# A change to a kernel

A Trainium2 kernel in raw Bass. Each change is traced through the code before it is run; then its result is given, and at the end why.

## The inputs

The reference program's inputs, by name, type and shape:

~~~text
x: float32 [4, 512, 256]
ctx_1024: float32 [4, 64, 256]
L0_attn_w_q: float32 [256, 256]
L0_attn_w_k: float32 [256, 256]
L0_attn_w_v: float32 [256, 256]
L0_attn_w_o: float32 [256, 256]
L0_xattn_wq: float32 [256, 256]
L0_xattn_bq: float32 [256]
L0_xattn_wk: float32 [256, 256]
L0_xattn_bk: float32 [256]
L0_xattn_wv: float32 [256, 256]
L0_xattn_bv: float32 [256]
L0_xattn_wo: float32 [256, 256]
L0_xattn_bo: float32 [256]
L0_ffn_router_w: float32 [8, 256]
L0_ffn_w1: float32 [8, 1024, 256]
L0_ffn_w2: float32 [8, 256, 1024]
~~~

## The kernel

This version passes the check below. Parts that the changes do not touch are left out, as marked.

~~~python
from contextlib import ExitStack
import concourse.bass as bass
from concourse import mybir
F32 = mybir.dt.float32
BF16 = mybir.dt.bfloat16
I32 = mybir.dt.int32
U32 = mybir.dt.uint32
ALU = mybir.AluOpType
ACT = mybir.ActivationFunctionType
AX = mybir.AxisListType
P = 128
NB, S, D = 4, 512, 256
H, HD = 16, 16
SC = 64
T = NB * S
NT = T // P
QT = S // P
KD = D // P
NE, FF = 8, 1024
KF = FF // P
HG = 4
NU = H // HG
VW = 32
SCALE = HD ** -0.5
EPS = 1e-5
Q_PART = (0, 0, 1, 1, 0, 2)
K_PART = (0, 1, 0, 1, 2, 0)
ROWS = HD * len(Q_PART)
MROWS = ROWS + 3
M3W = 96
CAP = T // P
NSLOT = (2 * T) // P + NE - 1
PAD_BLOCK = NE * CAP
NO_TOKEN = 2 * T
def decoder_layer(nc, x, xT, ctxT, wqT, wkT, wvT, woT, xwq, xbq, xwk, xbk, xwv, xbv, xwo, xbo,
                  rwT, w1T, w2T, out, dbg=None):
    ctx = ExitStack()
    KB = 1024
    BASE = 16512
    R_CONST = BASE
    R_Q = R_CONST + 11 * KB + 768
    R_K = R_Q + 64 * KB
    R_V = R_K + 64 * KB
    R_O = R_V + 16 * KB
    R_P = R_O + 32 * KB
    R_END = R_P + 20 * KB
    assert R_END <= nc.sbuf_usable_end, (R_END, nc.sbuf_usable_end)
    place = {}
    def sb(name, cols, dt, region, rows=P):
        width = cols * (2 if dt == BF16 else 4)
        at = place.get(region, region)
        place[region] = at + (width + 31) // 32 * 32
        return nc.alloc_sbuf_tensor_at(name, [rows, cols], dt, offset=at)
    def sem(name):
        return ctx.enter_context(nc.semaphore(name))
    def ds(start, n):
        return slice(start, start + n) if isinstance(start, int) else bass.ds(start, n)
    identf = sb("identf", P, F32, R_CONST)
    identb = sb("identb", P, BF16, R_CONST)
    onesrc = sb("onesrc", 512, BF16, R_CONST, 3)
    one = sb("one", 1, F32, R_CONST)
    ahead = sb("ahead", 3, F32, R_CONST)
    halves = sb("halves", NT, F32, R_CONST)
    ltri = sb("ltri", P, BF16, R_CONST)
    onesb = sb("onesb", P, BF16, R_CONST)
# ... lines 66 to 69 left out
    pad_meta = sb("pad_meta", 2 * (PAD_BLOCK + 1), F32, R_CONST)
    meta = [sb(f"meta{k}", 2 * NT, F32, R_CONST) for k in range(2)]
    lg = sb("lg", QT * NE, F32, R_CONST)
    pr = sb("pr", QT * NE, F32, R_CONST)
    rmx = sb("rmx", QT, F32, R_CONST)
    rsum = sb("rsum", QT, F32, R_CONST)
    same = sb("same", QT * NE, F32, R_CONST)
    falling = sb("falling", NE, F32, R_CONST)
    first = sb("first", QT, F32, R_CONST)
    top = sb("top", 2 * QT * NE, F32, R_CONST)
    sel = sb("sel", QT * NE, BF16, R_CONST)
    more = sb("more", NE, F32, R_CONST)
    base = sb("base", NE, BF16, R_CONST)
    pos = sb("pos", QT * NE, F32, R_CONST)
    prod = sb("prod", 2 * QT * NE, F32, R_CONST)
    slot = sb("slot", 2 * QT, U32, R_CONST)
    cnt = sb("cnt", NE, F32, R_CONST, 1)
    ntile = sb("ntile", NE, F32, R_CONST, 1)
    spare = sb("spare", NE, F32, R_CONST, 1)
    ends = sb("ends", NE, F32, R_CONST, 1)
    wide = sb("wide", NSLOT * NE, F32, R_CONST, 1)
    wide2 = sb("wide2", NSLOT * NE, F32, R_CONST, 1)
    planf = [sb(f"planf{i}", NSLOT, F32, R_CONST, 1) for i in range(3)]
    plan = [sb(f"plan{i}", NSLOT, I32, R_CONST, 1) for i in range(2)]
    nmx = [sb(f"nmx{i}", HG * QT, F32, R_CONST) for i in range(2)]
    mres = [sb(f"mres{i}", HG * QT, F32, R_CONST) for i in range(2)]
    m3 = [sb(f"m3_{i}", M3W, BF16, R_CONST) for i in range(2)]
    mT = [sb(f"mT{i}", P, BF16, R_CONST, 3 * HG * QT) for i in range(2)]
    assert place[R_CONST] <= R_Q
    qst = sb("qst", NB * H * S, BF16, R_Q, MROWS)
    kst = sb("kst", NB * H * S, BF16, R_K, MROWS)
    vall = sb("vall", NT * D, F32, R_V)
    parts = [sb(f"parts{i}", KD * 3 * S, BF16, R_O) for i in range(2)]
    tmp = [sb(f"tmp{i}", KD * S, F32, R_O) for i in range(2)]
# ... lines 104 to 113 left out
    place[R_V] = R_V
    xr = sb("xr", NT * D, F32, R_V)
    place[R_P] = R_P
    wo_s = sb("wo_s", wn, F32, R_P)
# ... lines 118 to 128 left out
    X_REG = R_K
# ... lines 130 to 143 left out
    Y_REG = R_K + 48 * KB
# ... lines 145 to 154 left out
    EW = KD * FF + KF * D
# ... lines 156 to 160 left out
    xt = [sb(f"xt{i}", D, F32, R_O) for i in range(2)]
# ... lines 162 to 168 left out
    ps = ctx.enter_context(nc.psum_tensor("ps", [P, 8, 512], F32))
    scr = [nc.dram_tensor(f"scr{n}", [NB, D, 3, S], BF16).ap() for n in "qk"]
    scr2 = nc.dram_tensor("scr_q2", [NB, D, 3, S], BF16).ap()
    scrk2 = nc.dram_tensor("scr_k2", [D, 3, NB * SC], BF16).ap()
    x2d = nc.dram_tensor("x2d", [T, D], F32).ap()
    acc = nc.dram_tensor("acc", [T, D], F32).ap()
    metas = nc.dram_tensor("metas", [(PAD_BLOCK + 1) * P, 2], F32).ap()
# ... lines 176 to 189 left out
    s_rec = [sem(f"sum_inverse_{n}") for n in range(2)]
    s_on = [sem(f"o_normed_{n}") for n in range(2)]
    s_tp2 = [sem(f"o_back_{n}") for n in range(2)]
    s_o2 = [sem(f"o_copied_{n}") for n in range(2)]
# ... lines 194 to 215 left out
    s_exp2 = sem("probs2_ready")
    s_pv2 = sem("pv2_done")
    s_oev2 = sem("o2_ready")
    s_xb = sem("bias_added")
    s_x2 = [sem("x2_stored"), sem("acc_stored")]
    s_lg = sem("logits_ready")
    s_lgc = sem("logits_copied")
    s_rx = sem("router_exp_ready")
    s_rt = sem("routing_step")
    s_sel = sem("selection_ready")
    s_pos = sem("positions_ready")
    s_slot = sem("slots_ready")
    s_disp = sem("metas_scattered")
    s_cum = sem("counts_ready")
    s_cnt = sem("count_matmul_ready")
    s_plan = sem("plan_step")
    s_planned = sem("plan_ready")
    s_we = sem("expert_weights_loaded")
    s_mt = [sem(f"meta_loaded_{n}") for n in range(4)]
    s_g = [sem(f"x_gathered_{n}") for n in range(2)]
    s_tpx = sem("tile_x_turned")
    s_xtT = sem("tile_x_copied")
    s_mm1 = sem("hidden_ready")
    s_h = sem("gelu_ready")
    s_tph = sem("hidden_turned")
# ... lines 241 to 246 left out
    s_fv = sem("final_var_eps")
    s_xt0 = sem("gather_buffers_cleared")
    s_fr = sem("final_rstd_ready")
    s_fn = sem("final_normed")
# ... lines 251 to 273 left out
    def bank(n, k=1):
        return ps[:, n:n + k, :].rearrange("p a b -> p (a b)")
    FILLED = 13
    LG_STEP, SEL_STEP, POS_STEP, RT = 2, 17, 18, 21
    block = ctx.enter_context(nc.Block())
    def max_tile(w, k):
        return k if isinstance(w, int) and w == 0 else 9 * w - 1 + k + k // 4
    def max_turned(w, last=False):
        return 9 * w + (8 if last else 12)
    def tile_slot(j, k, first=False):
        return 2 * (k % 2 if first else (j + 1 + k + k // 4) % 2)
    def proj_bank(b, which):
        return 4 + 2 * ((3 * b + which) % 2)
    def max2_rows(queue, b):
        queue.wait_ge(s_m2c, b + 1)
        for hh in range(2):
            for r in range(3):
                queue.dma_start(qst[ROWS + r:ROWS + r + 1, ds(b * H * S + hh * H * S // 2, H * S // 2)]
                             .rearrange("p (a t) -> p a t", t=P),
                             mT2[8 * QT * r:8 * QT * (r + 1), hh * P:(hh + 1) * P]).then_inc(s_m2l, 16)
    @block.sync
    def _(sp):
# ... lines 296 to 303 left out
        sp.wait_ge(s_pad, 1)
        sp.dma_start(metas.rearrange("(p a) c -> p (a c)", p=P), pad_meta[:, :]).then_inc(s_padded, 16)
        def make_stacks(b):
            for qk in range(2):
                sp.wait_ge(s_p3, 2 * b + qk + 1)
                sp.dma_start(scr[qk][ds(b, 1)].rearrange("b (m p) r t -> p (b m) (r t)", p=P),
                             parts[qk][:, :].rearrange("p (m a) -> p m a", m=KD)).then_inc(s_st[qk], 16)
            sp.wait_ge(s_stack, 192 * b)
            for qk, stack, part in ((0, qst, Q_PART), (1, kst, K_PART)):
                sp.wait_ge(s_st[qk], 16 * (b + 1))
                for g, r in enumerate(part):
                    sp.dma_start(stack[HD * g:HD * g + HD, ds(b * H * S, H * S)].rearrange("d (h t) -> d h t", h=H),
                                 scr[qk][ds(b, 1), :, r].rearrange("b (h d) t -> d (b h) t", d=HD)).then_inc(s_stack, 16)
        def max_rows(w, j, last=False):
            sp.wait_ge(s_mfree, max_turned(w, last) + 1)
            for r in range(3):
                sp.dma_start(qst[ROWS + r:ROWS + r + 1, ds(w * HG * S, HG * S)].rearrange("p (a t) -> p a t", t=P),
                             mT[j % 2][HG * QT * r:HG * QT * (r + 1), :]).then_inc(s_mrow[j % 2], 16)
# ... lines 322 to 357 left out
        def load_expert(e):
            if e > 0:
                sp.wait_ge(s_we, 32 * e)
            sp.dma_start(wexp[:, ds(e * EW, KD * FF)].rearrange("p (k f) -> p k f", k=KD),
                         w1T[ds(e, 1)].rearrange("e (k p) f -> p (e k) f", p=P)).then_inc(s_we, 16)
            sp.dma_start(wexp[:, ds(e * EW + KD * FF, KF * D)].rearrange("p (k n) -> p k n", k=KF),
                         w2T[ds(e, 1)].rearrange("e (k p) n -> p (e k) n", p=P)).then_inc(s_we, 16)
        for b in range(NB - 1):
            max2_rows(sp, b + 1)
            sp.wait_ge(s_pv2, QT * (b + 1))
            load_expert(b)
        sp.wait_ge(s_pv2, QT * NB)
        for e in range(NB - 1, NE - 1):
            load_expert(e)
        sp.wait_ge(s_pos, NB)
        sp.wait_ge(s_x2[0], 16 * NB)
        sp.wait_ge(s_x2[1], 16 * NB)
        load_expert(NE - 1)
        sp.wait_ge(s_planned, 1)
        sp.wait_ge(s_disp, 16 * 2 * NT)
        def load_meta(t, j):
            row = sp.value_load(plan[1][0:1, ds(t, 1)], min_val=0, max_val=PAD_BLOCK * P)
            sp.dma_start(mt[j][:, :], metas[ds(row, P), :]).then_inc(s_mt[j], 16)
        for t in range(4):
            load_meta(t, t)
        with sp.Fori(0, NSLOT // 4 - 1) as i:
            for j in range(4):
                sp.wait_ge(s_sc, 16 * (4 * i + j + 1))
                load_meta(4 * i + j + 4, j)
        for t in range(NSLOT // 4 * 4, NSLOT):
            sp.wait_ge(s_sc, 16 * (t - 3))
            load_meta(t, t % 4)
# ... lines 390 to 399 left out
    def _(pool):
        pool.memset(identf[:, :], 0.0).then_inc(s_ident, 1)
        pool.memset(onesrc[:, :], 1.0).then_inc(s_const, 1)
        pool.memset(one[:, :], 1.0).then_inc(s_const, 1)
        pool.memset(ahead[:, 0:1], 0.0).then_inc(s_oev, 1)
        pool.memset(ahead[:, 1:2], 0.0).then_inc(s_oev2, 1)
        pool.memset(ahead[:, 2:3], 0.0).then_inc(s_mrow[1], 16)
        pool.wait_ge(s_ident, 1)
        pool.wait_ge(s_const, 2)
# ... lines 409 to 414 left out
        def copy(to, of):
            v = one[0:of.shape[0], :]
            for _ in of.shape[2:]:
                v = v.unsqueeze(1)
            return pool.tensor_tensor(to, of, v.to_broadcast(list(of.shape)), ALU.mult)
# ... lines 420 to 422 left out
        def split_rest(b):
            for qk in range(2):
                t_v = tmp[qk][:, :].rearrange("p (m t) -> p m t", m=KD)
                p_v = parts[qk][:, :].rearrange("p (m r t) -> p m r t", m=KD, r=3)
                pool.wait_ge(s_r1, 2 * b + qk + 1)
                copy(p_v[:, :, 1, :], t_v).then_inc(s_p2, 1)
                pool.wait_ge(s_p2, 2 * b + qk + 1)
                pool.tensor_tensor(p_v[:, :, 2, :], t_v, p_v[:, :, 1, :], ALU.subtract).then_inc(s_p3, 1)
        for par in range(2):
            pool.memset(vu[par][:, :], 1.0).then_inc(s_vu, 1)
        def v_unit(u, b, j):
            pool.wait_ge(s_vu, u + 2)
            if isinstance(u, int) and u < 2:
                pass
            else:
                pool.wait_ge(s_pv, 4 * u - 4)
            copy(
                vu[j % 2][:, :].rearrange("p (t h c) -> p t h c", t=QT, h=HG)[:, :, :, 0:HD],
                vall[:, ds(b * QT * D, QT * D)].rearrange("p (t n) -> p t n", t=QT)[:, :, HG * HD * j:HG * HD * (j + 1)]
                .rearrange("p t (h d) -> p t h d", h=HG)).then_inc(s_vu, 1)
        def max_parts(w, j):
            pool.wait_ge(s_mfree, max_tile(w, 7) + 1)
            mx, rs, out3 = nmx[j % 2], mres[j % 2], m3[j % 2][:, 0:3 * HG * QT].rearrange("p (r a) -> p r a", r=3)
            if not (isinstance(w, int) and w < 2):
                pool.wait_ge(s_mready, max_turned(w - 2) + 1)
            copy(out3[:, 0, :], mx[:, :]).then_inc(s_msplit, 1)
            pool.wait_ge(s_msplit, 3 * w + 1)
            pool.tensor_tensor(rs[:, :], mx[:, :], out3[:, 0, :], ALU.subtract).then_inc(s_msplit, 1)
            pool.wait_ge(s_msplit, 3 * w + 2)
            copy(out3[:, 1, :], rs[:, :]).then_inc(s_msplit, 1)
            pool.wait_ge(s_msplit, 3 * w + 3)
            pool.tensor_tensor(out3[:, 2, :], rs[:, :], out3[:, 1, :], ALU.subtract).then_inc(s_m3, 1)
# ... lines 455 to 470 left out
        def fill(ins):
            filled[0] += 1
            ins.then_inc(s_fill, 1)
# ... lines 474 to 482 left out
        for m, step, n, start in ((first_row, T, NE, 0), (steps, P, CAP, 0), (numbers, 1, NSLOT, 0), (falling, -1, NE, NE)):
            fill(pool.iota(m[:, :], [[step, n]], base=start, channel_multiplier=0, allow_small_or_imprecise_dtypes=True))
        for k in range(2):
            fill(pool.iota(meta[k][:, :].bitcast(I32).rearrange("p (n c) -> p n c", c=2)[:, :, 0], [[P, NT]],
                           base=0, channel_multiplier=1))
        assert filled[0] == FILLED
        def rstd_of(ph, b):
            pool.wait_ge(s_mv[ph], QT * (b + 1))
            pool.tensor_scalar(ve[:, :], mv[:, :].rearrange("p (t c) -> p t c", c=2)[:, :, 1], EPS, None, ALU.add).then_inc(s_ve[ph], 1)
            pool.wait_ge(s_ve[ph], b + 1)
            pool.tensor_tensor(rstd[:, :], ve[:, :], halves[:, 0:QT], ALU.pow).then_inc(s_rstd[ph], 1)
        def split_q2(b):
            pool.wait_ge(s_q2c[2], b + 1)
            p_v = parts2[:, :].rearrange("p (m r t) -> p m r t", m=KD, r=3)
            pool.tensor_tensor(p_v[:, :, 2, :], q2t[:, :].rearrange("p (m t) -> p m t", m=KD), p_v[:, :, 1, :],
                               ALU.subtract).then_inc(s_q2c[3], 1)
# ... lines 499 to 515 left out
        def v2_batch(b):
            pool.wait_ge(s_pv2, QT * b)
            copy(v2u[0:SC, :].rearrange("p (h c) -> p h c", c=VW)[:, :, 0:HD],
                             v2all[:, ds(b * D, D)].rearrange("p (h d) -> p h d", d=HD)).then_inc(s_v2u, 1)
        def add_bias(b):
            v = xr[:, ds(b * QT * D, QT * D)].rearrange("p (t n) -> p t n", t=QT)
            pool.tensor_tensor(v, v, bo_s[:, :].unsqueeze(1).to_broadcast([P, QT, D]), ALU.add).then_inc(s_xb, 1)
        pool.wait_ge(s_v2, 1)
        pool.wait_ge(s_v2u, 10)
        pool.wait_ge(s_late, 16 * 11)
        pool.wait_ge(s_tp3[0], 2 * NB)
        v2_batch(0)
        add_bias(0)
        with pool.Fori(1, NB) as b:
            v2_batch(b)
            add_bias(b)
        pool.wait_ge(s_padded, 16)
        def scatter_metas(b, k):
            pool.wait_ge(s_slot, b + 1)
            for t in range(QT):
                pool.indirect_dma_start(metas, bass.IndirectOffsetOnAxis(slot[:, k * QT + t:k * QT + t + 1], 0),
                                        meta[k][:, 2 * (QT * b + t):2 * (QT * b + t + 1)], None).then_inc(s_disp, 16)
        for b in range(NB + 2):
            if b >= 2:
                scatter_metas(b - 2, 0)
            if b < NB:
                rstd_of(1, b)
            if b >= 2:
                scatter_metas(b - 2, 1)
        nothing, last_row = pool.alloc_register("nothing"), pool.alloc_register("last_row")
        pool.reg_mov(nothing, 0)
        def checked():
            pool.reg_add(last_row, nothing, T - 1)
            return dict(bounds_check=last_row, oob_is_err=False)
        def gather(t, j, turn):
            pool.wait_ge(s_mt[j % 4], 16 * (turn + 1))
            if not (isinstance(t, int) and t < 2):
                pool.wait_ge(s_tpx, t - 1)
            pool.indirect_dma_start(xt[j % 2][:, :], None, x2d,
                                    bass.IndirectOffsetOnAxis(mt[j % 4][:, 0:1].bitcast(U32), 0),
                                    **checked()).then_inc(s_g[j % 2], 16)
        def scatter(t, j):
            pool.wait_ge(s_yw, t + 1)
            pool.wait_ge(s_sc, 16 * t)
            pool.indirect_dma_start(acc, bass.IndirectOffsetOnAxis(mt[j % 4][:, 0:1].bitcast(U32), 0),
                                    yw[j % 2][:, :], None, **checked(),
                                    compute_op=ALU.add).then_inc(s_sc, 16)
        pool.wait_ge(s_on[1], NT)
        for i in range(2):
            pool.memset(xt[i][:, :], 0.0).then_inc(s_xt0, 1)
        pool.wait_ge(s_xt0, 2)
        pool.wait_ge(s_x2[0], 16 * NB)
        pool.wait_ge(s_x2[1], 16 * NB)
        for t in range(3):
            gather(t, t, 0)
        for t in range(4):
            gather(t + 3, t + 3, (t + 3) // 4)
            scatter(t, t)
        with pool.Fori(1, NSLOT // 4) as i:
            for j in range(4):
                gather(4 * i + j + 3, j + 3, i + (j + 3) // 4)
                scatter(4 * i + j, j)
# ... lines 578 to 581 left out
        for b in range(NB):
            sl = slice(QT * b, QT * (b + 1))
            pool.wait_ge(s_fs, 2 * QT * (b + 1))
            pool.tensor_scalar(fve[:, sl], fmv[:, :].rearrange("p (t c) -> p t c", c=2)[:, sl, 1], EPS, None, ALU.add).then_inc(s_fv, 1)
            pool.wait_ge(s_fv, b + 1)
            pool.tensor_tensor(frs[:, sl], fve[:, sl], halves[:, 0:QT], ALU.pow).then_inc(s_fr, 1)
    @block.scalar
    def _(act):
        for b in range(NB):
            for qk in range(2):
                act.wait_ge(s_proj, 3 * b + qk + 1)
                act.wait_ge(s_st[qk], 16 * b)
                act.activation(parts[qk][:, :].rearrange("p (m r t) -> p m r t", m=KD, r=3)[:, :, 0, :],
                               ps[:, proj_bank(b, qk):proj_bank(b, qk) + 2, :], ACT.Copy, scale=SCALE if qk == 0 else 1.0).then_inc(s_p1, 1)
            act.wait_ge(s_proj, 3 * b + 3)
            act.activation(vall[:, ds(b * QT * D, QT * D)], bank(proj_bank(b, 2), 2), ACT.Copy).then_inc(s_vev, 1)
        def exps(u):
            for n in range(HG * QT):
                act.wait_ge(s_e, HG * QT * u + n + 1)
                if n % HG == 0 and not (isinstance(u, int) and 4 * u + n // HG < 2):
                    act.wait_ge(s_pv, 4 * u + n // HG - 1)
                act.activation(probs[n % 8][:, :], ps[:, 4 + n % 3, :], ACT.Exp).then_inc(s_exp, 1)
# ... lines 604 to 607 left out
        def copy_o2(ph, n):
            act.wait_ge(s_tp2[ph], n + 1)
            act.activation(o2[n % 2][:, :], ps[:, 2 + n % 2, 0:D], ACT.Copy).then_inc(s_o2[ph], 1)
        def copy_xT(ph, b, pair):
            act.wait_ge(s_tp3[ph], 2 * b + pair + 1)
            act.activation(xTs[:, :].rearrange("p (k t) -> p k t", k=KD)[:, :, 2 * P * pair:2 * P * (pair + 1)],
                           ps[:, 6, :].rearrange("p (k t) -> p k t", k=KD), ACT.Copy).then_inc(s_xTs[ph], 1)
# ... lines 615 to 628 left out
        def q2_out(b, m):
            act.wait_ge(s_q2, 2 * b + m + 1)
            act.wait_ge(s_q2c[3], b)
            act.activation(q2t[:, m * S:(m + 1) * S], ps[:, 7 - m, :], ACT.Identity, bias=bq4_s[:, m:m + 1],
                           scale=SCALE).then_inc(s_q2t, 1)
        def q2_part1(b):
            act.wait_ge(s_q2t, 2 * b + 2)
            act.wait_ge(s_q2st, 16 * b)
            act.activation(q_v[:, :, 0, :], q2t_v, ACT.Copy).then_inc(s_q2c[0], 1)
        def q2_part2(b):
            act.wait_ge(s_q2c[1], b + 1)
            act.activation(q_v[:, :, 1, :], q2t_v, ACT.Copy).then_inc(s_q2c[2], 1)
# ... lines 641 to 663 left out
        def exps2(b):
            for h in range(H):
                act.wait_ge(s_e2, H * b + h + 1)
                if h % HG == 0 and not (isinstance(b, int) and h < 8):
                    act.wait_ge(s_pv2, NU * b + h // HG - 1)
                act.activation(probs2[h % 8][0:SC, :], ps[0:SC, 4 + h % 2, :], ACT.Exp).then_inc(s_exp2, 1)
# ... lines 670 to 673 left out
        def store_x2(b):
            for k, dst in enumerate((x2d, acc)):
                act.dma_start(dst.rearrange("(n p) d -> p n d", p=P)[:, QT * b:QT * (b + 1), :],
                              x_v[:, QT * b:QT * (b + 1), :]).then_inc(s_x2[k], 16)
# ... lines 678 to 681 left out
                copy_o2(1, QT * b)
            if b > 0:
                copy_xT(1, b - 1, 1)
                store_x2(b - 1)
            for t in range(1, QT - 1):
                if b < NB:
                    copy_o2(1, QT * b + t)
            if b < NB:
                copy_o2(1, QT * b + QT - 1)
            if b > 0:
                act.wait_ge(s_rt, RT * (b - 1) + LG_STEP)
                act.activation(pr[:, :], lg[:, :], ACT.Exp).then_inc(s_rx, 1)
        def copy_xtT(t):
            act.wait_ge(s_tpx, t + 1)
            act.activation(xtT[:, :], ps[:, 6, 0:D], ACT.Copy).then_inc(s_xtT, 1)
        def gelu(t):
            act.wait_ge(s_mm1, t + 1)
            act.activation(hid[:, :], bank(0, 2), ACT.Gelu).then_inc(s_h, 1)
        copy_xtT(0)
        gelu(0)
        copy_xtT(1)
        with act.Fori(0, NSLOT // 4) as i:
            for j in range(4):
                gelu(4 * i + j + 1)
                copy_xtT(4 * i + j + 2)
# ... lines 707 to 712 left out
    def _(dve):
        def rest_of_part1(b, qk):
            dve.wait_ge(s_p1, 2 * b + qk + 1)
            dve.wait_ge(s_p3, 2 * b)
            at = proj_bank(b, qk)
            dve.scalar_tensor_tensor(
                out=tmp[qk][:, :].rearrange("p (m t) -> p m t", m=KD), in0=ps[:, at:at + 2, :],
                scalar=SCALE if qk == 0 else 1.0,
                in1=parts[qk][:, :].rearrange("p (m r t) -> p m r t", m=KD, r=3)[:, :, 0, :],
                op0=ALU.mult, op1=ALU.subtract).then_inc(s_r1, 1)
        def row_max(w, k, j):
            if k == 0 and not (isinstance(w, int) and w < 2):
                dve.wait_ge(s_m3, w + 1)
            n = max_tile(w, k)
            dve.wait_ge(s_mready, n + 1)
            slot = tile_slot(j, k, isinstance(w, int) and w == 0)
            dve.tensor_reduce(nmx[j % 2][:, 2 * k:2 * k + 2], ps[:, slot:slot + 2, :], AX.X, ALU.max,
                              negate=True).then_inc(s_mfree, 1)
        def max_T(w, b, j, last=False):
            n = max_turned(w, last)
            dve.wait_ge(s_mready, n + 1)
            dve.wait_ge(s_mrow[j % 2], 48 * (2 * b + j // 2) + 16 * (j % 2))
            slot = 2 * (j % 2)
            dve.tensor_copy(mT[j % 2][:, :], ps[:, slot, :].bitcast(BF16)[0:3 * HG * QT, 0:P]).then_inc(s_mfree, 1)
        for b in range(NB):
            w = b - 2
# ... lines 739 to 745 left out
        def unit(u, b, j, last):
            for k in range(8):
                if not (last and j >= 2):
                    row_max(u + 2, k, j + 2)
                if k == 3 and not (last and j == 3):
                    max_T(u + 1, b, j + 1, last and j == 2)
            dve.wait_ge(s_pv, 4 * u + 4)
            dve.tensor_copy(oT[:, ds(u * S, S)], ps[:, 7, :]).then_inc(s_oev, 1)
# ... lines 754 to 760 left out
        def norm_o(ph, n):
            o_v = ps[:, n % 2, :].rearrange("p (h c) -> p h c", c=VW)
            dve.wait_ge(s_tp1[ph], n + 1)
            dve.reciprocal(rec[n % 2][:, :].unsqueeze(2), o_v[:, :, HD:HD + 1]).then_inc(s_rec[ph], 1)
            dve.wait_ge(s_rec[ph], n + 1)
            dve.tensor_tensor(osb[n % 2][:, :].rearrange("p (h d) -> p h d", d=HD), o_v[:, :, 0:HD],
                              rec[n % 2][:, :].unsqueeze(2).to_broadcast([P, H, HD]), ALU.mult).then_inc(s_on[ph], 1)
        def add_residual(ph, n):
            t = n % QT
            dve.wait_ge(s_op[ph], n + 1)
            dve.tensor_tensor(ybuf[t][:, :], ps[:, 4 + n % 2, 0:D], xr[:, n * D:(n + 1) * D], ALU.add).then_inc(s_y[ph], 1)
            dve.wait_ge(s_y[ph], n + 1)
            dve.bn_stats(bst[t][:, :], ybuf[t][:, :]).then_inc(s_bn[ph], 1)
            dve.wait_ge(s_bn[ph], n + 1)
            dve.bn_aggr(mv[:, 2 * t:2 * t + 2], bst[t][:, :]).then_inc(s_mv[ph], 1)
        def normalise(ph, b):
            dve.wait_ge(s_rstd[ph], b + 1)
            for t in range(QT):
                n = QT * b + t
                dve.tensor_scalar(xr[:, n * D:(n + 1) * D], ybuf[t][:, :], mv[:, 2 * t:2 * t + 1], rstd[:, t:t + 1],
                                  ALU.subtract, ALU.mult).then_inc(s_xn[ph], 1)
        def end_of_attention(ph, b, other):
            for step in range(QT + 2):
                if b < NB and step < QT:
                    norm_o(ph, QT * b + step)
                if b < NB and step >= 2:
                    add_residual(ph, QT * b + step - 2)
                if step == (QT if ph == 0 else 2):
                    other()
        dve.wait_ge(s_c, 1)
        dve.wait_ge(s_late, 16 * 11)
        def nothing():
            pass
        def k2_rest():
            dve.wait_ge(s_k2c[1], 1)
            k2t_v = k2t[:, :].rearrange("p (m t) -> p m t", m=KD)
            dve.tensor_tensor(k2t_v, k2t_v, k2parts[:, :].rearrange("p (m r t) -> p m r t", m=KD, r=3)[:, :, 0, :],
                              ALU.subtract).then_inc(s_k2c[2], 1)
        def v2_bias():
            dve.wait_ge(s_c, 2)
            dve.tensor_tensor(v2all[:, :].rearrange("p (b n) -> p b n", b=NB), bank(6, 2)[0:SC, :].rearrange("p (b n) -> p b n", b=NB),
                              bv_s[:, :].unsqueeze(1).to_broadcast([SC, NB, D]), ALU.add).then_inc(s_v2, 1)
        def q2_rest(b):
            dve.wait_ge(s_q2c[0], b + 1)
            q2t_v = q2t[:, :].rearrange("p (m t) -> p m t", m=KD)
            dve.tensor_tensor(q2t_v, q2t_v, parts2[:, :].rearrange("p (m r t) -> p m r t", m=KD, r=3)[:, :, 0, :],
                              ALU.subtract).then_inc(s_q2c[1], 1)
        k2_rest()
        v2_bias()
        dve.wait_ge(s_xr, 16)
        for b in range(NB + 1):
            end_of_attention(0, b, nothing if b == 0 else (lambda: q2_rest(b - 1)))
            if b < NB:
                normalise(0, b)
        def row_max2(b, t):
            dve.wait_ge(s_m2r, QT * b + t + 1)
            if t == 0:
                dve.wait_ge(s_m2p, b)
            dve.tensor_reduce(nmx2[:, :].rearrange("p (h t) -> p h t", t=QT)[:, :, t],
                              bank(2 * (t % 2), 2).rearrange("p (h k) -> p h k", k=SC), AX.X, ALU.max,
                              negate=True).then_inc(s_m2f, 1)
        def max2_parts(b):
            dve.wait_ge(s_m2f, QT * (b + 1))
            dve.wait_ge(s_m2t, b)
            def v(t):
                return t[:, :].rearrange("p (g a) -> p g a", g=2)
# ... lines 827 to 834 left out
        def max2_T(b):
            dve.wait_ge(s_m2t, b + 1)
            dve.wait_ge(s_m2l, 96 * b)
            dve.tensor_copy(mT2[:, :], ps[:, 6, :].bitcast(BF16)[0:3 * 8 * QT, 0:2 * P]).then_inc(s_m2c, 1)
        def o2_out(b, g):
            dve.wait_ge(s_pv2, NU * b + g + 1)
            dve.tensor_copy(oT[:, ds((NU * b + g) * S, S)], ps[:, 7, :]).then_inc(s_oev2, 1)
        def cross_batch(b, has_max, has_turn):
            if has_turn:
                max2_parts(b + 1)
            for g in range(NU):
                if has_max:
                    row_max2(b + 2, g)
                if g == 1 and has_turn:
                    max2_T(b + 1)
                o2_out(b, g)
# ... lines 851 to 860 left out
        def v3(t):
            return t[:, :].rearrange("p (t e) -> p t e", e=NE)
        def over_experts(v):
            return v.unsqueeze(2).to_broadcast([P, QT, NE])
        def over_tiles(v):
            return v.unsqueeze(1).to_broadcast([P, QT, NE])
        def choice(k):
            return top[:, k * QT * NE:(k + 1) * QT * NE].rearrange("p (t e) -> p t e", e=NE)
        done = [0]
        def step(ins):
            done[0] += 1
            ins.then_inc(s_rt, 1)
            dve.wait_ge(s_rt, done[0])
        def router_logits(b):
            assert done[0] == RT * b
            dve.wait_ge(s_lg, b + 1)
            logits = ps[:, 7, 0:QT * NE].rearrange("p (t e) -> p t e", e=NE)
            step(dve.tensor_reduce(rmx[:, :], logits, AX.X, ALU.max, negate=True))
            step(dve.tensor_tensor(v3(lg), logits, over_experts(rmx[:, :]), ALU.add))
            assert done[0] == RT * b + LG_STEP
        def probabilities(b):
            dve.wait_ge(s_rx, b + 1)
            step(dve.tensor_reduce(rsum[:, :], v3(pr), AX.X, ALU.add))
            step(dve.reciprocal(rsum[:, :], rsum[:, :]))
            step(dve.tensor_tensor(v3(pr), v3(pr), over_experts(rsum[:, :]), ALU.mult))
        def choose(b, k):
            weight = meta[k][:, :].rearrange("p (n c) -> p n c", c=2)[:, QT * b:QT * (b + 1), 1]
            step(dve.tensor_reduce(weight, v3(pr), AX.X, ALU.max))
            step(dve.tensor_tensor(v3(same), v3(pr), over_experts(weight), ALU.is_equal))
            step(dve.tensor_tensor(v3(same), v3(same), over_tiles(falling[:, :]), ALU.mult))
            step(dve.tensor_reduce(first[:, :], v3(same), AX.X, ALU.max))
            step(dve.tensor_tensor(choice(k), over_tiles(falling[:, :]), over_experts(first[:, :]), ALU.is_equal))
        def second_choice(b):
            step(dve.scalar_tensor_tensor(out=v3(pr), in0=choice(0), scalar=-2.0, in1=v3(pr), op0=ALU.mult, op1=ALU.add))
            choose(b, 1)
            step(dve.tensor_tensor(v3(sel), choice(0), choice(1), ALU.add))
            assert done[0] == RT * b + SEL_STEP
        def slots(b):
            dve.wait_ge(s_pos, b + 1)
            step(dve.tensor_tensor(v3(pos), ps[:, 7, 64:64 + QT * NE].rearrange("p (t e) -> p t e", e=NE),
                                   over_tiles(first_row[:, :]), ALU.add))
            assert done[0] == RT * b + POS_STEP
            step(dve.tensor_tensor(prod[:, :].rearrange("p (k a) -> p k a", k=2), top[:, :].rearrange("p (k a) -> p k a", k=2),
                                   pos[:, :].unsqueeze(1).to_broadcast([P, 2, QT * NE]), ALU.mult))
            dve.wait_ge(s_disp, 16 * 2 * QT * b)
            with nc.allow_low_precision(reason="row numbers are whole"):
                dve.tensor_reduce(slot[:, :], prod[:, :].rearrange("p (a e) -> p a e", e=NE), AX.X, ALU.add).then_inc(s_slot, 1)
            step(dve.tensor_reduce(more[:, :], sel[:, :].rearrange("p (t e) -> p e t", e=NE), AX.X, ALU.add))
            step(dve.tensor_tensor(base[:, :], base[:, :], more[:, :], ALU.add))
            assert done[0] == RT * (b + 1)
        dve.wait_ge(s_xb, NB)
        dve.wait_ge(s_fill, FILLED)
        for b in range(NB + 2):
            routed = 1 <= b <= NB
            end_of_attention(1, b, (lambda: slots(b - 2)) if b >= 2 else nothing)
            if routed:
                router_logits(b - 1)
                probabilities(b - 1)
                choose(b - 1, 0)
            if b < NB:
                normalise(1, b)
            if routed:
                second_choice(b - 1)
        planned = [0]
        def plan_step(ins):
            planned[0] += 1
            ins.then_inc(s_plan, 1)
            dve.wait_ge(s_plan, planned[0])
        w3 = wide[:, 0:NE * CAP].rearrange("p (e j) -> p e j", j=CAP)
        w2 = wide[:, 0:NE * NE].rearrange("p (e j) -> p e j", j=NE)
        wt = wide[:, :].rearrange("p (t e) -> p t e", e=NE)
        wt2 = wide2[:, :].rearrange("p (t e) -> p t e", e=NE)
        tne = [1, NSLOT, NE]
        dve.wait_ge(s_cnt, 1)
        plan_step(dve.tensor_copy(cnt[:, :], ps[0:1, 7, 128:128 + NE]))
        plan_step(dve.tensor_tensor(w3, cnt[:, :].unsqueeze(2).to_broadcast([1, NE, CAP]),
                                    steps[:, :].unsqueeze(1).to_broadcast([1, NE, CAP]), ALU.is_gt))
        plan_step(dve.tensor_reduce(ntile[:, :], w3, AX.X, ALU.add))
        plan_step(dve.tensor_tensor(w2, upto[:, :].rearrange("p (e j) -> p e j", j=NE),
                                    ntile[:, :].unsqueeze(1).to_broadcast([1, NE, NE]), ALU.mult))
        plan_step(dve.tensor_reduce(ends[:, :], w2, AX.X, ALU.add))
        plan_step(dve.tensor_scalar(spare[:, :], ntile[:, :], -1.0, float(CAP), ALU.mult, ALU.add))
        plan_step(dve.tensor_tensor(wt, numbers[:, :].unsqueeze(2).to_broadcast(tne),
                                    ends[:, :].unsqueeze(1).to_broadcast(tne), ALU.is_ge))
        plan_step(dve.tensor_reduce(planf[0][:, :], wt, AX.X, ALU.add))
        plan_step(dve.tensor_scalar(planf[0][:, :], planf[0][:, :], float(NE - 1), None, ALU.min))
        plan_step(dve.tensor_copy(plan[0][:, :], planf[0][:, :]))
        plan_step(dve.tensor_tensor(wt2, wt, spare[:, :].unsqueeze(1).to_broadcast(tne), ALU.mult))
        plan_step(dve.tensor_reduce(planf[1][:, :], wt2, AX.X, ALU.add))
        plan_step(dve.tensor_tensor(planf[1][:, :], planf[1][:, :], numbers[:, :], ALU.add))
        plan_step(dve.tensor_scalar(planf[2][:, :], planf[1][:, :], float(PAD_BLOCK), float(P), ALU.min, ALU.mult))
        dve.tensor_copy(plan[1][:, :], planf[2][:, :]).then_inc(s_planned, 1)
        def copy_hT(t):
            dve.wait_ge(s_tph, t + 1)
            dve.tensor_copy(hidT[:, :], bank(2, 2)).then_inc(s_hT, 1)
        def weigh(t, j):
            dve.wait_ge(s_mm2, t + 1)
            if not (isinstance(t, int) and t < 2):
                dve.wait_ge(s_sc, 16 * (t - 1))
            dve.tensor_scalar(yw[j % 2][:, :], ps[:, 4 + j % 2, 0:D], mt[j % 4][:, 1:2], None, ALU.mult).then_inc(s_yw, 1)
        for t in range(2):
            copy_hT(t)
# ... lines 963 to 985 left out
    def _(pe):
        pe.wait_ge(s_w, 48)
        def max_half(w, h2, j):
            k, i = h2 // 2, h2 % 2
            h, qt = k // 2, 2 * (k % 2) + i
            if i == 0:
                n = max_tile(w, k)
                if not (isinstance(w, int) and n < 2):
                    pe.wait_ge(s_mfree, n - 1)
            slot = tile_slot(j, k, isinstance(w, int) and w == 0)
            mm = pe.matmul(ps[:, slot + i, :], qst[0:ROWS, ds((w * HG + h) * S + qt * P, P)],
                           kst[0:ROWS, ds((w * HG + h) * S, S)], start=True, stop=True)
            if i == 1:
                mm.then_inc(s_mready, 1)
        def max_turn(w, j, last=False):
            pe.wait_ge(s_m3, w + 3)
            pe.wait_ge(s_mfree, max_turned(w, last) - 1)
            slot = 2 * (j % 2)
            pe.transpose(ps[:, slot, :].bitcast(BF16)[0:M3W, 0:P], m3[j % 2][:, :],
                         identb[:, :]).then_inc(s_mready, 1)
# ... lines 1006 to 1024 left out
            def between():
                if w < 0:
                    return
                for _ in range(2):
                    if at[0] == 8 and w == 1:
                        max_turn(0, 0)
                    if at[0] < 16:
                        max_half(w, at[0], w)
                        at[0] += 1
# ... lines 1034 to 1041 left out
        def exp_tile(u, n):
            kt, h = n // HG, n % HG
            if n >= 3:
                pe.wait_ge(s_exp, HG * QT * u + n - 2)
            pe.matmul(ps[:, 4 + n % 3, :], kst[:, ds((u * HG + h) * S + kt * P, P)],
                      qst[:, ds((u * HG + h) * S, S)], start=True, stop=True).then_inc(s_e, 1)
        def pv(u, b, kt, j):
            if kt == 0:
                pe.wait_ge(s_oev, u + 1)
                pe.wait_ge(s_vu, u + 3)
            pe.wait_ge(s_exp, HG * QT * u + HG * (kt + 1))
            for h in range(HG):
                mm = pe.matmul(ps[VW * h:VW * (h + 1), 7, :],
                               vu[j % 2][:, (kt * HG + h) * VW:(kt * HG + h + 1) * VW],
                               probs[(kt % 2) * HG + h][:, :], start=(kt == 0), stop=(kt == QT - 1))
            mm.then_inc(s_pv, 1)
        HALVES = (3, 4, 4, 1, 4)
# ... lines 1059 to 1101 left out
        def turn_o(ph, n):
            if n >= 2:
                pe.wait_ge(s_on[ph], n - 1)
            for g in range(NU):
                mm = pe.transpose(ps[:, n % 2, g * P:(g + 1) * P],
                                  oT[:, (n // QT * NU + g) * S + n % QT * P:(n // QT * NU + g) * S + (n % QT + 1) * P],
                                  identf[:, :])
            mm.then_inc(s_tp1[ph], 1)
        def turn_back(ph, n):
            pe.wait_ge(s_on[ph], n + 1)
            if n >= 2:
                pe.wait_ge(s_o2[ph], n - 1)
            for k in range(KD):
                mm = pe.transpose(ps[:, 2 + n % 2, k * P:(k + 1) * P], osb[n % 2][:, k * P:(k + 1) * P], identf[:, :])
            mm.then_inc(s_tp2[ph], 1)
        def out_proj(ph, n):
            pe.wait_ge(s_o2[ph], n + 1)
            if n >= 2:
                pe.wait_ge(s_y[ph], n - 1)
            for k in range(KD):
                mm = pe.matmul(ps[:, 4 + n % 2, 0:D], o2[n % 2][:, k * P:(k + 1) * P],
                               (wo_s, xwo_s)[ph][:, k * D:(k + 1) * D], start=(k == 0), stop=(k == KD - 1))
            mm.then_inc(s_op[ph], 1)
        def turn_x(ph, b, pair):
            pe.wait_ge(s_xn[ph], QT * b + 2 * pair + 2)
            if pair == 1:
                pe.wait_ge(s_xTs[ph], 2 * b + 1)
            for i in range(2):
                n = QT * b + 2 * pair + i
                for k in range(KD):
                    mm = pe.transpose(ps[:, 6, k * 2 * P + i * P:k * 2 * P + (i + 1) * P],
                                      xr[:, n * D + k * P:n * D + (k + 1) * P], identf[:, :])
            mm.then_inc(s_tp3[ph], 1)
        def end_of_attention(ph, b, others):
            for step in range(QT + 2):
                if b < NB and step < QT:
                    turn_o(ph, QT * b + step)
                if b < NB and 1 <= step <= QT:
                    turn_back(ph, QT * b + step - 1)
                if b < NB and step >= 2:
                    out_proj(ph, QT * b + step - 2)
                if step < len(others):
                    others[step]()
        def q2_proj(b, m):
            pe.wait_ge(s_xTs[0], 2 * b + 2)
            pe.wait_ge(s_q2t, 2 * b)
            for k in range(KD):
                mm = pe.matmul(ps[:, 7 - m, :], xwq_s[:, k * D + m * P:k * D + (m + 1) * P],
                               xTs[:, k * S:(k + 1) * S], start=(k == 0), stop=(k == KD - 1))
            mm.then_inc(s_q2, 1)
        pe.wait_ge(s_v2, 1)
        def turn_x_q(b, pair):
            if pair == 0:
                pe.wait_ge(s_q2t, 2 * b)
            turn_x(0, b, pair)
# ... lines 1157 to 1159 left out
        def max2_tile(b, t):
            if not (isinstance(b, int) and b == 0 and t < 2):
                pe.wait_ge(s_m2f, QT * b + t - 1)
            slot = 2 * (t % 2)
            for h in range(H):
                mm = pe.matmul(ps[:, slot + h // 8, (h % 8) * SC:(h % 8 + 1) * SC],
                               qst[0:ROWS, ds((b * H + h) * S + t * P, P)],
                               k2st[0:ROWS, ds((h * NB + b) * SC, SC)], start=True, stop=True)
            mm.then_inc(s_m2r, 1)
        def max2_turn(b):
            pe.wait_ge(s_m2p, b + 1)
            pe.wait_ge(s_m2c, b)
            for g in range(2):
                mm = pe.transpose(ps[:, 6, :].bitcast(BF16)[0:3 * 8 * QT, g * P:(g + 1) * P],
                                  m32[:, g * 3 * 8 * QT:(g + 1) * 3 * 8 * QT], identb[:, :])
            mm.then_inc(s_m2t, 1)
        def exp2_tile(b, h):
            if h >= 2:
                pe.wait_ge(s_exp2, H * b + h - 1)
            pe.matmul(ps[0:SC, 4 + h % 2, :], k2st[0:MROWS, ds((h * NB + b) * SC, SC)],
                      qst[0:MROWS, ds((b * H + h) * S, S)], start=True, stop=True).then_inc(s_e2, 1)
        def pv2(b, g):
            pe.wait_ge(s_exp2, H * b + HG * (g + 1))
            pe.wait_ge(s_oev2, NU * b + g + 1)
            for h in range(HG * g, HG * (g + 1)):
                mm = pe.matmul(ps[VW * (h % HG):VW * (h % HG + 1), 7, :], v2u[:, h * VW:(h + 1) * VW],
                               probs2[h % 8][:, :], start=True, stop=True)
            mm.then_inc(s_pv2, 1)
# ... lines 1188 to 1214 left out
        cross_batch(NB - 1, False, False)
        def logits(b, tiles):
            pe.wait_ge(s_xTs[1], 2 * b + 2)
            if b > 0:
                pe.wait_ge(s_rt, RT * (b - 1) + POS_STEP)
            for t in tiles:
                for k in range(KD):
                    mm = pe.matmul(ps[:, 7, t * NE:(t + 1) * NE], xTs[:, k * S + t * P:k * S + (t + 1) * P],
                                   rw_s[:, k * NE:(k + 1) * NE], start=(k == 0), stop=(k == KD - 1))
            if tiles[-1] == QT - 1:
                mm.then_inc(s_lg, 1)
        def positions(b):
            pe.wait_ge(s_rt, RT * b + SEL_STEP)
            at = 64
            pe.matmul(ps[:, 7, at:at + QT * NE], ltri[:, :], sel[:, :], start=True, stop=False)
            for t in range(QT - 1):
                pe.matmul(ps[:, 7, at + (t + 1) * NE:at + QT * NE].rearrange("p (t e) -> p t e", e=NE), onesb[:, :],
                          sel[:, t * NE:(t + 1) * NE].unsqueeze(1).to_broadcast([P, QT - 1 - t, NE]), start=False, stop=False)
            pe.matmul(ps[:, 7, at:at + QT * NE].rearrange("p (t e) -> p t e", e=NE), onesb[:, :],
                      base[:, :].unsqueeze(1).to_broadcast([P, QT, NE]), start=False, stop=True).then_inc(s_pos, 1)
        pe.wait_ge(s_fill, FILLED)
        pe.wait_ge(s_oev2, NB * NU + 1)
        def turn_x_and_place(b):
            turn_x(1, b, 1)
            if b > 0:
                positions(b - 1)
        for b in range(NB + 1):
            end_of_attention(1, b, [] if b == 0 else [
                lambda: turn_x(1, b - 1, 0), lambda: turn_x_and_place(b - 1), lambda: logits(b - 1, (0, 1)),
                lambda: logits(b - 1, (2, 3))])
        positions(NB - 1)
        pe.wait_ge(s_rt, RT * NB)
        pe.matmul(ps[:, 7, 128:128 + NE], onesb[:, :], base[:, :], start=True, stop=True).then_inc(s_cnt, 1)
        def expert_of(t):
            return pe.value_load(plan[0][0:1, ds(t, 1)], min_val=0, max_val=NE - 1)
        def turn_tile(t, j, turn):
            pe.wait_ge(s_g[j % 2], 16 * (turn + 1))
            if not (isinstance(t, int) and t == 0):
                pe.wait_ge(s_xtT, t)
            for k in range(KD):
                mm = pe.transpose(ps[:, 6, k * P:(k + 1) * P], xt[j % 2][:, k * P:(k + 1) * P], identf[:, :])
            mm.then_inc(s_tpx, 1)
        def hidden(t):
            e = expert_of(t)
            pe.wait_ge(s_we, 32 * (e + 1))
            pe.wait_ge(s_xtT, t + 1)
            for n in range(2):
                for k in range(KD):
                    mm = pe.matmul(ps[:, n, :], xtT[:, k * P:(k + 1) * P], wexp[:, ds(e * EW + k * FF + n * 512, 512)],
                                   start=(k == 0), stop=(k == KD - 1))
            mm.then_inc(s_mm1, 1)
        def turn_hidden(t):
            pe.wait_ge(s_h, t + 1)
            if not (isinstance(t, int) and t == 0):
                pe.wait_ge(s_hT, t)
            for f in range(KF):
                mm = pe.transpose(ps[:, 2 + f // 4, f % 4 * P:(f % 4 + 1) * P], hid[:, f * P:(f + 1) * P], identf[:, :])
            mm.then_inc(s_tph, 1)
        def expert_out(t, j):
            e = expert_of(t)
            pe.wait_ge(s_hT, t + 1)
            if not (isinstance(t, int) and t < 2):
                pe.wait_ge(s_yw, t - 1)
            for f in range(KF):
                mm = pe.matmul(ps[:, 4 + j % 2, 0:D], hidT[:, f * P:(f + 1) * P],
                               wexp[:, ds(e * EW + KD * FF + f * D, D)], start=(f == 0), stop=(f == KF - 1))
            mm.then_inc(s_mm2, 1)
        def tile(t, j, i):
            last = isinstance(t, int)
            turn_hidden(t)
            if not (last and t + 1 >= NSLOT):
                hidden(t + 1)
            if not (last and t + 2 >= NSLOT):
                turn_tile(t + 2, j, 2 * i + j // 2 + 1)
            expert_out(t, j)
# ... lines 1290 to 1301 left out
def kernel(x, ctx_1024, L0_attn_w_q, L0_attn_w_k, L0_attn_w_v, L0_attn_w_o, L0_xattn_wq, L0_xattn_bq, L0_xattn_wk,
# ... lines 1303 to 1319 left out
    args = {n[3:]: nc.dram_tensor(n, a.shape, mybir.dt.from_np(a.dtype), kind="ExternalInput").ap()
            for n, a in arrays.items()}
    args["out"] = nc.dram_tensor("out_rows", [T, D], F32, kind="ExternalOutput").ap()
# ... lines 1323 to 1326 left out
~~~

## The check

Each version is built for the chip and then run in the instruction-level simulator with its race detector on. The run must end, and the outputs must be finite and agree with the reference within bounds. A version can fail by a data race, a semaphore race, a deadlock, NaN or inf, wrong values, a read of memory that it has not written, or a refusal by the build. The simulator fills memory that was never written with NaN and refuses most reads of bytes that still belong to an earlier tile.

## Change 1, to the kernel above

~~~diff
--- before.py
+++ after.py
@@ -82,7 +82,7 @@
     base = sb("base", NE, BF16, R_CONST)
     pos = sb("pos", QT * NE, F32, R_CONST)
     prod = sb("prod", 2 * QT * NE, F32, R_CONST)
-    slot = sb("slot", 2 * QT, U32, R_CONST)
+    slot = [sb(f"slot{i}", 2 * QT, U32, R_CONST) for i in range(2)]
     cnt = sb("cnt", NE, F32, R_CONST, 1)
     ntile = sb("ntile", NE, F32, R_CONST, 1)
     spare = sb("spare", NE, F32, R_CONST, 1)
@@ -533,13 +533,17 @@
         def scatter_metas(b, k):
             pool.wait_ge(s_slot, b + 1)
             for t in range(QT):
-                pool.indirect_dma_start(metas, bass.IndirectOffsetOnAxis(slot[:, k * QT + t:k * QT + t + 1], 0),
+                pool.indirect_dma_start(metas, bass.IndirectOffsetOnAxis(slot[b % 2][:, k * QT + t:k * QT + t + 1], 0),
                                         meta[k][:, 2 * (QT * b + t):2 * (QT * b + t + 1)], None).then_inc(s_disp, 16)
         for b in range(NB + 2):
             if b >= 2:
                 scatter_metas(b - 2, 0)
             if b < NB:
                 rstd_of(1, b)
+            if b == NB:
+                pool.wait_ge(s_on[1], NT)
+                for i in range(2):
+                    pool.memset(xt[i][:, :], 0.0).then_inc(s_xt0, 1)
             if b >= 2:
                 scatter_metas(b - 2, 1)
         nothing, last_row = pool.alloc_register("nothing"), pool.alloc_register("last_row")
@@ -560,9 +564,6 @@
             pool.indirect_dma_start(acc, bass.IndirectOffsetOnAxis(mt[j % 4][:, 0:1].bitcast(U32), 0),
                                     yw[j % 2][:, :], None, **checked(),
                                     compute_op=ALU.add).then_inc(s_sc, 16)
-        pool.wait_ge(s_on[1], NT)
-        for i in range(2):
-            pool.memset(xt[i][:, :], 0.0).then_inc(s_xt0, 1)
         pool.wait_ge(s_xt0, 2)
         pool.wait_ge(s_x2[0], 16 * NB)
         pool.wait_ge(s_x2[1], 16 * NB)
@@ -691,6 +692,7 @@
             if b > 0:
                 act.wait_ge(s_rt, RT * (b - 1) + LG_STEP)
                 act.activation(pr[:, :], lg[:, :], ACT.Exp).then_inc(s_rx, 1)
+        act.activation(ahead[:, 2:3], ahead[:, 1:2], ACT.Gelu)
         def copy_xtT(t):
             act.wait_ge(s_tpx, t + 1)
             act.activation(xtT[:, :], ps[:, 6, 0:D], ACT.Copy).then_inc(s_xtT, 1)
@@ -779,18 +781,16 @@
                 n = QT * b + t
                 dve.tensor_scalar(xr[:, n * D:(n + 1) * D], ybuf[t][:, :], mv[:, 2 * t:2 * t + 1], rstd[:, t:t + 1],
                                   ALU.subtract, ALU.mult).then_inc(s_xn[ph], 1)
-        def end_of_attention(ph, b, other):
+        def end_of_attention(ph, b, others):
             for step in range(QT + 2):
                 if b < NB and step < QT:
                     norm_o(ph, QT * b + step)
                 if b < NB and step >= 2:
                     add_residual(ph, QT * b + step - 2)
-                if step == (QT if ph == 0 else 2):
-                    other()
+                if step in others:
+                    others[step]()
         dve.wait_ge(s_c, 1)
         dve.wait_ge(s_late, 16 * 11)
-        def nothing():
-            pass
         def k2_rest():
             dve.wait_ge(s_k2c[1], 1)
             k2t_v = k2t[:, :].rearrange("p (m t) -> p m t", m=KD)
@@ -809,7 +809,7 @@
         v2_bias()
         dve.wait_ge(s_xr, 16)
         for b in range(NB + 1):
-            end_of_attention(0, b, nothing if b == 0 else (lambda: q2_rest(b - 1)))
+            end_of_attention(0, b, {} if b == 0 else {QT: lambda: q2_rest(b - 1)})
             if b < NB:
                 normalise(0, b)
         def row_max2(b, t):
@@ -902,25 +902,26 @@
             assert done[0] == RT * b + POS_STEP
             step(dve.tensor_tensor(prod[:, :].rearrange("p (k a) -> p k a", k=2), top[:, :].rearrange("p (k a) -> p k a", k=2),
                                    pos[:, :].unsqueeze(1).to_broadcast([P, 2, QT * NE]), ALU.mult))
-            dve.wait_ge(s_disp, 16 * 2 * QT * b)
+            if b >= 2:
+                dve.wait_ge(s_disp, 16 * 2 * QT * (b - 1))
             with nc.allow_low_precision(reason="row numbers are whole"):
-                dve.tensor_reduce(slot[:, :], prod[:, :].rearrange("p (a e) -> p a e", e=NE), AX.X, ALU.add).then_inc(s_slot, 1)
+                dve.tensor_reduce(slot[b % 2][:, :], prod[:, :].rearrange("p (a e) -> p a e", e=NE), AX.X, ALU.add).then_inc(s_slot, 1)
             step(dve.tensor_reduce(more[:, :], sel[:, :].rearrange("p (t e) -> p e t", e=NE), AX.X, ALU.add))
             step(dve.tensor_tensor(base[:, :], base[:, :], more[:, :], ALU.add))
             assert done[0] == RT * (b + 1)
         dve.wait_ge(s_xb, NB)
         dve.wait_ge(s_fill, FILLED)
         for b in range(NB + 2):
-            routed = 1 <= b <= NB
-            end_of_attention(1, b, (lambda: slots(b - 2)) if b >= 2 else nothing)
-            if routed:
-                router_logits(b - 1)
-                probabilities(b - 1)
-                choose(b - 1, 0)
+            others = {}
+            if b >= 2:
+                others[0] = lambda: choose(b - 2, 0)
+                others[1] = lambda: second_choice(b - 2)
+                others[2] = lambda: slots(b - 2)
+            if 1 <= b <= NB:
+                others[QT + 1] = lambda: (router_logits(b - 1), probabilities(b - 1))
+            end_of_attention(1, b, others)
             if b < NB:
                 normalise(1, b)
-            if routed:
-                second_choice(b - 1)
         planned = [0]
         def plan_step(ins):
             planned[0] += 1
@@ -1234,14 +1235,10 @@
                       base[:, :].unsqueeze(1).to_broadcast([P, QT, NE]), start=False, stop=True).then_inc(s_pos, 1)
         pe.wait_ge(s_fill, FILLED)
         pe.wait_ge(s_oev2, NB * NU + 1)
-        def turn_x_and_place(b):
-            turn_x(1, b, 1)
-            if b > 0:
-                positions(b - 1)
         for b in range(NB + 1):
             end_of_attention(1, b, [] if b == 0 else [
-                lambda: turn_x(1, b - 1, 0), lambda: turn_x_and_place(b - 1), lambda: logits(b - 1, (0, 1)),
-                lambda: logits(b - 1, (2, 3))])
+                lambda: turn_x(1, b - 1, 0), lambda: turn_x(1, b - 1, 1), lambda: positions(b - 2) if b >= 2 else None,
+                lambda: logits(b - 1, (0, 1)), lambda: logits(b - 1, (2, 3))])
         positions(NB - 1)
         pe.wait_ge(s_rt, RT * NB)
         pe.matmul(ps[:, 7, 128:128 + NE], onesb[:, :], base[:, :], start=True, stop=True).then_inc(s_cnt, 1)
~~~

### Trace

1. The hunks in order.
   - `slot` (8 U32, 32 bytes) becomes two buffers, `slot0` and `slot1`.
   - Pool: `scatter_metas` indexes `slot[b % 2]`. The two `xt` memsets and their `s_on[1]` wait move into the scatter loop at `b == NB`.
   - ACT: one unsignalled Gelu from `ahead[:, 1:2]` into `ahead[:, 2:3]`.
   - DVE: `end_of_attention` takes a dict of steps. `nothing` goes, and the `q2_rest` call is re-expressed.
   - DVE `slots(b)`: the wait `s_disp >= 128*b` becomes `s_disp >= 128*(b-1)`, only for b >= 2, and the reduce writes `slot[b % 2]`.
   - DVE loop: `choose(.,0)`, `second_choice`, `slots` run at steps 0, 1, 2 of the next batch; `router_logits` and `probabilities` run at step 5.
   - PE: `positions(b-2)` moves from step 1 to step 2, and the logits to steps 3 and 4. Bank 7 is involved.

2. Space. The constants grow by 32 bytes. The printed buffers of `R_CONST` come to 9632 bytes against 11*1024+768 = 12032, and lines 66 to 69 are left out. At their used shapes (`first_row` 32, `steps` 64, `numbers` 160, `upto` 256) the total is about 10144 before growth. There is room.

3. The step assertions. `router_logits(0)` runs at b=1 with done=0, giving 2; `probabilities` gives 5. At b=2, `choose(0,0)` gives 10, and `second_choice` adds 1+5+1, giving 17 = SEL_STEP. In `slots(0)` the first step gives 18 = POS_STEP, `prod` 19, `more` 20, `base` 21 = RT. `router_logits(1)` at step 5 of b=2 asserts 21. The last trip, b=5, runs batch 3 from 68 to 84, and PE's count matmul waits for `RT * NB` = 84. The lambdas read the loop's b while they are called within that trip, so the late binding is harmless.

4. Could PE and DVE lock at b=2?
   - PE step 0 is `turn_o(8)` and `turn_x(1,1,0)`, which needs `s_xn[1] >= 6`. `normalise(1,1)` gives that at the end of DVE's b=1 trip.
   - That trip's step 5 waits for `s_lg >= 1`, from PE step 4 of b=1, and for `s_rx >= 1`, from ACT after `s_rt >= 2`. Both lie before the point where PE needs `s_xn`.
   - PE step 2 is `turn_o(10)`, `turn_back(9)`, `out_proj(8)`, then `positions(0)` behind `s_rt >= 17`. DVE reaches 17 in its step 1, needing only `turn_o(9)`.
   - DVE step 2 does `norm_o(10)` and `add_residual(8)` before `slots(0)` waits for `s_pos >= 1`. PE has issued those producers ahead of `positions(0)`.
   - `logits(1)` at step 3 waits for `s_rt >= 18`, reached by the first step of `slots(0)`.
   
   No cycle appears. ACT's lines 678 to 681 are left out, and the printed ACT order matches these needs.

5. Bank 7. Logits occupy columns 0 to 31 and positions 64 to 95. `positions(0)` rewrites the bank only after `s_rt >= 17`, later than the logits read at step 1 of batch 0. `logits(1)` starts only after DVE has read positions. The accumulation group in `positions` is consecutive on PE, so no foreign `start=True` lands inside it. That is sound.

6. Data held longer. `pr` must survive from `probabilities(b-1)` to `second_choice` a batch later. ACT overwrites `pr` only after `s_rt >= RT*b + 2`, from the next `router_logits`, which DVE issues after `slots`. `lg` is rewritten there too, after the previous exp was waited for through `s_rx`. Both close.

7. The Gelu. Column 1 of `ahead` was written by the memset that increments `s_oev2`; PE's first `pv2` waits for that, and ACT waited on `s_pv2`. Column 2's memset increments `s_mrow[1]` by 16, which `max_T` with j=1 waits for, long before. Nothing printed reads column 2. This is harmless.

8. The moved memsets. At Pool b=4, `scatter_metas(2, 0)` has waited for `s_slot >= 3`, and that rests on DVE's b=4 step 2 and PE's `positions(2)`, which follows `turn_back(15)` and `normalise(1,3)`. The explicit `s_on[1] >= 16` is kept. The later `s_xt0 >= 2` wait stays ahead of the gathers. Norms up to 15 finish in DVE's b=3 trip, so no stall arises. The exact bytes at `R_O` depend on left-out lines, but the last printed users there are behind those waits.

9. The slot buffers. `slots(0)` writes `slot[0]`, `slots(1)` `slot[1]`, `slots(2)` `slot[0]` again. What proves that batch 0's eight scatters have finished reading `slot[0]`? `dve.wait_ge(s_disp, 16 * 2 * QT * (b - 1))` with b=2 is 128, equal to batch 0's eight increments of 16, if only those can have arrived.

10. Who else can have incremented `s_disp` by then? `scatter_metas(1, 0)` issues once `s_slot >= 2`, which `slots(1)` gives at DVE b=3 step 2. In the new code `slots(1)` has no `s_disp` wait, because of `if b >= 2`. Pool has no `s_disp` wait in its loop either. So at DVE b=4 step 2 both batch 0 (128) and up to all of batch 1 (another 128) may be outstanding on the one semaphore. Does queue order rescue this? The Trainium skill on DMA states that a DMA's engines finish independently, and that two DMAs in flight on one semaphore let a threshold be reached by the later one's increments before the earlier one has landed. SWDGE posts all 16 increments from separate engines. The count 128 can therefore be met by a mix of batch 0 and batch 1.

11. Was that so before? The old wait was `128*b` in `slots(b)`, when exactly b batches had been issued and batch b waited on that very `slots`. The threshold equalled every increment possible, so it named them all. The new threshold lies one batch short. `slots(3)` repeats it: it waits for 256 while batch 2 may bring the count to 384.

12. Does another path order batch 0 before batch 1? `rstd_of(1, 2)` and `rstd_of(1, 3)` wait on `s_mv`, a DVE count, not on DMA completion. SP's `s_disp >= 16 * 2 * NT` comes after all batches. Nothing does. Elsewhere the kernel splits such streams (`s_g` by parity, `s_mt` by four) or serialises them (`s_we`, `s_sc`), so each wait names its increments; this one alone does not.

13. Weighing. Steps 3 to 8 close. The fault is the `s_disp` wait in `slots(2)`: different DMAs' increments can meet it, on a schedule nothing forbids. The overwrite of `slot[0]` under a scatter still reading it is the consequence; the ambiguous wait comes first. Timing in one run would probably give right values, but a detector working on ordering should object. The forecast is a semaphore race at DVE's b=4 trip.

Verdict before the run: it fails with a semaphore race (chance of passing: 11 in 100).

### Result

The version failed with a semaphore race.

~~~text
SemaphoreRace: DVE (I-2913) waits for semaphore $174 metas_scattered >= 128, which can be met by Pool (I-1149) (incremented it to 16), Pool (I-1152) (incremented it to 32), Pool (I-1155) (incremented it to 48), Pool (I-1158) (incremented it to 64), Pool (I-1166) (incremented it to 80), Pool (I-1169) (incremented it to 96), Pool (I-1172) (incremented it to 112), Pool (I-1175) (incremented it to 128) and also by Pool (I-1179) (incremented it to 144), Pool (I-1182) (incremented it to 160), Pool (I-1185) (incremented it to 176), Pool (I-1188) (incremented it to 192), Pool (I-1196) (incremented it to 208), Pool (I-1199) (incremented it to 224), Pool (I-1202) (incremented it to 240), Pool (I-1205) (incremented it to 256): on hardware the wait may pass after either.
~~~

## Trying a fix

Steps 9 to 12 found it: DVE's wait in `slots(2)` for `metas_scattered >= 128` can be met by batch 0's eight scatters (16 to 128) or by batch 1's (144 to 256). Batch 1's increments must follow batch 0's; a Pool wait supplies that, also for `slots(3)`, without another semaphore.

~~~diff
--- before.py
+++ after.py
@@ -532,4 +532,6 @@
         pool.wait_ge(s_padded, 16)
         def scatter_metas(b, k):
+            if k == 0:
+                pool.wait_ge(s_disp, 16 * 2 * QT * b)
             pool.wait_ge(s_slot, b + 1)
             for t in range(QT):
~~~

Before batch b is scattered, Pool waits for `128 * b`, all that has been issued by then. Batch 1's increments therefore follow the 128 that `slots(2)` counts, and batch 2's follow the 256 of `slots(3)`. The two slot buffers still let `slots(1)` write while batch 0 is in flight. Pool waits only for DMAs already issued, so no cycle arises. The remaining risk is a hidden fault in the earlier `xt` memsets, whose neighbours in `R_O` are partly left out. Chance of passing: 87 in 100.

The patched version passed the check.

The run confirms that both waits in `slots` now name their increments and that the moved memsets raise no race here; the patched version was not run on a chip. The patch cures the fault but orders more than needed: a batch's scatters no longer overlap those before, and `rstd_of(1, 3)` and the moved memsets queue behind the new wait (before `rstd_of(1, 2)` its count is 0). The slot buffers stay doubled. A semaphore per slot buffer would need no such wait. The remark on the bytes at `R_O` was a guess at left-out lines.

## Why change 1 failed

The deciding rule is on the Trainium skill's DMA page: a DMA's engines finish independently, and two DMAs in flight on one semaphore can fill each other's count. Before the change the wait `16 * 2 * QT * b` covered every increment issued so far, and the next batch's scatters needed the `slots` call behind it.

On a chip the wait can pass early by the DMA page. Whether `slot[0]` would then change under a scatter is unclear: the page says Q7 cores build the descriptors, but not when the row numbers are read. Not run.

The trace in hindsight. Steps 10 and 11 decided it, and both hold. Step 5 names only the logits read at router step 1; router step 2 (`logits` added into `lg`) reads them too, still before 17. Recounted: 384 after batch 2 and 84 router steps hold, and the printed constants come to 9632 bytes. The first result confirms the wait in `slots(2)`; the case of `slots(3)` has the same form but is not in the message. The patched version, which keeps the reordered router steps, moved memsets and Gelu, supports the closures of steps 4 to 8. Step 2 used shapes of left-out buffers, step 4 left-out ACT lines and step 8 left-out `R_O` bytes.

To carry over. When a buffer of DMA operands is doubled and a wait is relaxed by one round, check that the threshold equals every increment that can have been issued by then; otherwise order the later increments after the counted ones, or give each buffer its own semaphore.
